# A change to a kernel

A Trainium2 kernel in Tile for eight cores. Each change is traced through the code before it is run; then its result is given, and at the end why.

## The inputs

From the reference program:

~~~python
kernel_name = 'mk_seq_postln_d1_jaxref_r4_5cb9ad'
_drawn_inputs = setup_float32
def setup_float32(seed: int=0):
    np.random.seed(seed)
    _w = jnp.asarray
    def _L0_attn_setup():
        import jax, jax.numpy as jnp
        import numpy as np
        B, S, E, H = (2, 512, 256, 16)
        D = E // H
        key = jax.random.key(0)
        ks = jax.random.split(key, 8)
        hidden_states = jax.random.normal(ks[0], (B, S, E), dtype=jnp.float32)
        Wq = jax.random.normal(ks[1], (E, E), dtype=jnp.float32) * 0.02
        Wk = jax.random.normal(ks[2], (E, E), dtype=jnp.float32) * 0.02
        Wv = jax.random.normal(ks[3], (E, E), dtype=jnp.float32) * 0.02
        bq = jnp.zeros((E,), jnp.float32)
        bk = jnp.zeros((E,), jnp.float32)
        bv = jnp.zeros((E,), jnp.float32)
        eye = jnp.eye(E, dtype=jnp.float32)
        Wfq = eye + jax.random.normal(ks[4], (E, E), dtype=jnp.float32) * 0.02
        Wfk = eye + jax.random.normal(ks[5], (E, E), dtype=jnp.float32) * 0.02
        bfq = jnp.zeros((E,), jnp.float32)
        bfk = jnp.zeros((E,), jnp.float32)
        return dict(hidden_states=hidden_states, Wq=Wq, bq=bq, Wk=Wk, bk=bk, Wv=Wv, bv=bv, Wfq=Wfq, bfq=bfq, Wfk=Wfk, bfk=bfk)
    _L0_attn_in = _L0_attn_setup()
    def _L0_ffn_setup():
        import jax, jax.numpy as jnp
        import numpy as np
        B, S, D, T = (4, 1024, 256, 8)
        key = jax.random.key(0)
        k1, k2, k3, k4 = jax.random.split(key, 4)
        x = jax.random.normal(k1, (B, S, D), dtype=jnp.float32)
        tile_sigs = jax.random.normal(k2, (T, D), dtype=jnp.float32)
        bound = 1.0 / np.sqrt(D)
        W = jax.random.uniform(k3, (T, D, D), minval=-bound, maxval=bound, dtype=jnp.float32)
        b = jax.random.uniform(k4, (T, D), minval=-bound, maxval=bound, dtype=jnp.float32)
        return {'x': x, 'tile_sigs': tile_sigs, 'W': W, 'b': b}
    _L0_ffn_in = _L0_ffn_setup()
    _d = {'L0_attn_hidden_states': _L0_attn_in['hidden_states'], 'L0_attn_Wq': _L0_attn_in['Wq'], 'L0_attn_bq': _L0_attn_in['bq'], 'L0_attn_Wk': _L0_attn_in['Wk'], 'L0_attn_bk': _L0_attn_in['bk'], 'L0_attn_Wv': _L0_attn_in['Wv'], 'L0_attn_bv': _L0_attn_in['bv'], 'L0_attn_Wfq': _L0_attn_in['Wfq'], 'L0_attn_bfq': _L0_attn_in['bfq'], 'L0_attn_Wfk': _L0_attn_in['Wfk'], 'L0_attn_bfk': _L0_attn_in['bfk'], 'L0_ffn_tile_sigs': _L0_ffn_in['tile_sigs'], 'L0_ffn_W': _L0_ffn_in['W'], 'L0_ffn_b': _L0_ffn_in['b']}
    _x0 = _d['L0_attn_hidden_states']
    _d['L0_attn_hidden_states'] = jax.random.normal(jax.random.fold_in(jax.random.key(0), 1), (4, 1024, 256), dtype=_x0.dtype)
    del _x0
    return _d
def setup_float32(seed=0):
    import zlib
    import numpy as np
    out = dict(_drawn_inputs(seed))
    spreads = {'L0_attn_bq': (0.0, 0.8),
     'L0_attn_bk': (0.0, 0.723),
     'L0_attn_bv': (0.0, 0.1),
     'L0_attn_bfq': (0.0, 0.414),
     'L0_attn_bfk': (0.0, 0.8)}
    factors = {'L0_attn_Wq': 3.13, 'L0_attn_Wfq': 3.15}
    for name, (base, spread) in spreads.items():
        noise = np.random.default_rng([zlib.crc32(name.encode()), seed]).standard_normal(out[name].shape)
        drawn = base * np.exp(spread * noise) if base else spread * noise
        out[name] = jnp.asarray(drawn.astype(out[name].dtype))
    for name, factor in factors.items():
        out[name] = (out[name] * factor).astype(out[name].dtype)
    return out
def setup_inputs():
    return {k: jnp.asarray(v).astype(jnp.bfloat16) for k, v in setup_float32(0).items()}
~~~

## The kernel

This version passes the check below.

~~~python
from contextlib import ExitStack
import concourse.bass as bass
from concourse import mybir
from concourse.libnrt import PhysicalAddress, logical_to_physical_core_id
from concourse.replica_groups import get_dma_mask_from_physical
ACT = mybir.ActivationFunctionType
ALU = mybir.AluOpType
AX = mybir.AxisListType
ET = mybir.EngineType
F32 = mybir.dt.float32
BF = mybir.dt.bfloat16
U32 = mybir.dt.uint32
EPS = 1e-5
PSUM = bass.MemoryType.PSUM
GROUPS = [list(range(8))]
def input_shard_spec():
    return {"L0_attn_hidden_states": (("core_a", "core_b"), "hbm", None)}
def kernel(tc, ins, outs):
    nc = tc.nc
    x_d = ins["L0_attn_hidden_states"]
    out_d = outs[0]
    pe, dve, act, pool = nc.tensor, nc.vector, nc.scalar, nc.gpsimd
    with (
        tc.tile_pool(name="const", bufs=1) as cp,
        tc.tile_pool(name="small", bufs=4) as sp,
        tc.tile_pool(name="xmp", bufs=4) as xp,
        tc.tile_pool(name="ps", bufs=4, space=PSUM) as ps,
        ExitStack() as es,
    ):
        def bank(tag, shape, dt=F32):
            return ps.tile(shape, dt, name=tag, bufs={"b": 3, "c": 4, "s": 1}[tag])
        wfk = cp.tile([128, 2, 256], BF, name="wfk")
        wk = cp.tile([128, 2, 256], BF, name="wk")
        x = cp.tile([128, 4, 256], BF, name="x")
        wv = cp.tile([128, 2, 256], BF, name="wv")
        wfq = cp.tile([128, 2, 256], BF, name="wfq")
        wq = cp.tile([128, 2, 256], BF, name="wq")
        wx = cp.tile([128, 8, 2, 256], BF, name="wx")
        bcol = cp.tile([128, 2, 2], BF, name="bcol")
        browk = cp.tile([1, 256], BF, name="browk")
        browq = cp.tile([128, 256], BF, name="browq")
        sig = cp.tile([128, 256], BF, name="sig")
        bx = cp.tile([128, 2, 256], BF, name="bx")
        every = cp.tile([128, 8, 4, 256], BF, name="every")
        kvx = cp.tile([128, 2, 136], BF, name="kvx")
        ident = cp.tile([128, 128], BF, name="ident")
        ones = cp.tile([128, 256], BF, name="ones")
        biask = cp.tile([128, 256], BF, name="biask")
        biasq = cp.tile([128, 256], BF, name="biasq")
        biasv = cp.tile([128, 256], BF, name="biasv")
        dve.memset(ones[:], 1.0)
        dve.memset(sig[:], 0.0)
        dve.memset(browq[:], 0.0)
        dve.memset(biasv[:], 0.0)
        dve.memset(biask[:], 0.0)
        dve.memset(bx[:], 0.0)
        dve.memset(biasq[:], 0.0)
        rm = lambda n: ins[n][:, :].rearrange("(o p) m -> p o m", p=128)
        cm = lambda n: ins[n][:, :].rearrange("(p c) e -> p c e", c=2)
        xv = x_d[:, :, :].flatten().rearrange("(p j f) -> p j f", p=128, j=4)
        with tc.manual_schedule(engines={ET.Pool, ET.SP}):
            pool.memset(ident[:], 0.0)
            pool.affine_select(out=ident[:], in_=ident[:], compare_op=ALU.not_equal, fill=1.0, base=0, pattern=[[-1, 128]], channel_multiplier=1)
            pool.dma_start(out=browk[:], in_=ins["L0_attn_bfk"][:].unsqueeze(0))
            pool.dma_start(out=browq[0:1, :], in_=ins["L0_attn_bfq"][:].unsqueeze(0))
            pool.dma_start(out=bcol[:, :, 1], in_=ins["L0_attn_bq"][:].rearrange("(p c) -> p c", c=2))
            nc.scalar.preload_act_table_set("natural_log_exp_and_others")
            nc.sync.dma_start(out=wfk[:], in_=rm("L0_attn_Wfk"))
            nc.scalar.dma_start(out=x[:, 0:2], in_=xv[:, 0:2])
            nc.sync.dma_start(out=wk[:], in_=cm("L0_attn_Wk"))
            nc.scalar.dma_start(out=bcol[:, :, 0], in_=ins["L0_attn_bk"][:].rearrange("(p c) -> p c", c=2))
            nc.sync.dma_start(out=wv[:], in_=rm("L0_attn_Wv"))
            nc.scalar.dma_start(out=x[:, 2:4], in_=xv[:, 2:4])
            nc.sync.dma_start(out=wfq[:], in_=rm("L0_attn_Wfq"))
            nc.sync.dma_start(out=wq[:], in_=cm("L0_attn_Wq"))
            pool.dma_start(out=biasv[0:1, :], in_=ins["L0_attn_bv"][:].unsqueeze(0))
            pool.dma_start(out=sig[0:8, :], in_=ins["L0_ffn_tile_sigs"][:, :])
            pool.dma_start(out=bx[0:8, 0, :], in_=ins["L0_ffn_b"][:, :])
            pool.dma_start(out=bx[8:16, 1, :], in_=ins["L0_ffn_b"][:, :])
            for h in range(4):
                nc.sync.dma_start(
                    out=wx[:, 2 * h : 2 * h + 2], in_=ins["L0_ffn_W"][2 * h : 2 * h + 2, :, :].rearrange("t (c p) e -> p t c e", p=128)
                )
        cc = es.enter_context(tc.collective(replica_groups=GROUPS, shared_outs=[kvx[:], every[:]], sems=6))
        bm = cp.tile([128, 136], BF, name="bm")
        pool.memset(bm[:], 1.0)
        bmv = bm[:, 0:128].rearrange("p (h d) -> p h d", d=16)
        bm8 = bm[:, 128:136]
        pool.affine_select(out=bm8, in_=bm8, compare_op=ALU.is_ge, fill=0.0, base=0, pattern=[[-16, 8]], channel_multiplier=1)
        pool.affine_select(out=bm8, in_=bm8, compare_op=ALU.is_ge, fill=0.0, base=15, pattern=[[16, 8]], channel_multiplier=-1)
        pool.affine_select(out=bmv, in_=bmv, compare_op=ALU.is_ge, fill=0.0, base=0, pattern=[[-16, 8], [0, 16]], channel_multiplier=1)
        pool.affine_select(out=bmv, in_=bmv, compare_op=ALU.is_ge, fill=0.0, base=15, pattern=[[16, 8], [0, 16]], channel_multiplier=-1)
        iota8 = cp.tile([128, 8], F32, name="iota8")
        pool.iota(iota8[:], pattern=[[1, 8]], base=0, channel_multiplier=0, allow_small_or_imprecise_dtypes=True)
        ohp = cp.tile([128, 2, 128], BF, name="ohp")
        pool.memset(ohp[:], 0.0)
        epst = cp.tile([128, 1], F32, name="epst")
        inv256 = cp.tile([128, 1], BF, name="inv256")
        cen0 = cp.tile([128, 128], BF, name="cen0")
        cen1 = cp.tile([128, 128], BF, name="cen1")
        xT = cp.tile([128, 2, 512], BF, name="xT")
        wfkT = cp.tile([128, 2, 256], BF, name="wfkT")
        wfqT = cp.tile([128, 2, 256], BF, name="wfqT")
        rhsk = cp.tile([128, 2, 512], BF, name="rhsk")
        rhsq = cp.tile([128, 2, 256], BF, name="rhsq")
        ek = cp.tile([128, 4, 256], BF, name="ek")
        va = cp.tile([128, 4, 2, 136], BF, name="va")
        kvo = cp.tile([128, 2, 136], BF, name="kvo")
        eq = cp.tile([128, 4, 256], BF, name="eq")
        qT = cp.tile([128, 2, 512], BF, name="qT")
        sgn = cp.tile([128, 256], BF, name="sgn")
        sgnT = cp.tile([128, 2, 8], BF, name="sgnT")
        sgnc = cp.tile([128, 2, 8], BF, name="sgnc")
        attn = cp.tile([128, 4, 256], BF, name="attn")
        xcT = cp.tile([128, 4, 2, 128], BF, name="xcT")
        attnT = cp.tile([128, 2, 512], BF, name="attnT")
        it = cp.tile([128, 8, 128], BF, name="it")
        sq = cp.tile([128, 4, 2, 128], BF, name="sq")
        idxB = cp.tile([128, 512], BF, name="idxB")
        mk = cp.tile([128, 8, 512], BF, name="mk")
        oh = cp.tile([128, 2, 128], BF, name="oh")
        z = cp.tile([128, 4, 256], BF, name="z")
        cen = [cen0, cen1]
        def js(j):
            return slice(j * 128, (j + 1) * 128)
        def wT(tags, src, strided):
            split = len(tags) == 2
            p = [bank(t, [128, 256], BF) for t in tags] if split else bank(tags, [128, 2, 256], BF)
            for c in range(2):
                for o in range(2):
                    blk = src[:, o, bass.DynSlice(c, 128, 2)] if strided else src[:, o, js(c)]
                    pe.transpose(p[c][:, js(o)] if split else p[:, c, js(o)], blk, ident[:])
            return p
        def product(tags, w, wfT):
            split = len(tags) == 2
            p = [bank(t, [128, 256]) for t in tags] if split else bank(tags, [128, 2, 256])
            for i in range(2):
                for c in range(2):
                    pe.matmul(p[i][:] if split else p[:, i, :], w[:, c, js(i)], wfT[:, c, :], start=c == 0, stop=c == 1)
            return p
        def x_T(tag, h):
            p = bank(tag, [128, 2, 256], BF)
            for j in range(2):
                for c in range(2):
                    pe.transpose(p[:, c, js(j)], x[:, 2 * h + j, js(c)], ident[:])
            return p
        pk, nmk, zk, rz, pv_ = [None] * 4, [None] * 4, [None] * 4, [None] * 4, [None] * 4
        def k_mm(tag, j):
            pk[j] = bank(tag, [128, 256])
            for c in range(2):
                pe.matmul(pk[j][:], xT[:, c, js(j)], rhsk[:, c, 0:256], start=c == 0, stop=False)
            pe.matmul(pk[j][:], ones[:, 0:128], biask[:], start=False, stop=True)
        def v_mm(tag, *tiles):
            p = bank(tag, [128, len(tiles), 256])
            for i, j in enumerate(tiles):
                pv_[j] = p[:, i]
                for c in range(2):
                    pe.matmul(pv_[j], xT[:, c, js(j)], rhsk[:, c, 256:512], start=c == 0, stop=False)
                pe.matmul(pv_[j], ones[:, 0:128], biasv[:], start=False, stop=True)
        def k_max(j):
            nmk[j] = sp.tile([128, 1], F32, name="nmk")
            dve.tensor_reduce(nmk[j][:], pk[j][:], AX.X, ALU.max, negate=True)
        def k_exp(j):
            zk[j] = sp.tile([128, 1], F32, name="zk")
            act.activation(ek[:, j, :], pk[j][:], ACT.Exp, bias=nmk[j][:], accum_out=zk[j][:])
        def k_rz(j):
            rz[j] = sp.tile([128, 1], F32, name="rz")
            dve.reciprocal(rz[j][:], zk[j][:])
            pool.tensor_copy(va[:, j, :, 128:136], rz[j][:].unsqueeze(2).to_broadcast([128, 2, 8]))
        def v_scale(j):
            src = pv_[j].rearrange("p (g d) -> p g d", g=2)
            if j < 3:
                dve.tensor_scalar(va[:, j, :, 0:128], src, rz[j][:], None, ALU.mult)
            else:
                act.activation(va[:, j, :, 0:128], src, ACT.Copy, scale=rz[j][:])
        def kv_mm(kv, j):
            for g in range(2):
                pe.matmul(kv[:, g, :], ek[:, j, js(g)], va[:, j, g, :], start=j == 0 and g == 0, stop=j == 3 and g == 1)
        pq, nmq = [None] * 4, [None] * 4
        def q_mm(tag, j):
            pq[j] = bank(tag, [128, 256])
            for c in range(2):
                pe.matmul(pq[j][:], xT[:, c, js(j)], rhsq[:, c, :], start=c == 0, stop=False)
            pe.matmul(pq[j][:], ones[:, 0:128], biasq[:], start=False, stop=True)
        def q_max(j):
            nmq[j] = sp.tile([128, 1], F32, name="nmq")
            dve.tensor_reduce(nmq[j][:], pq[j][:], AX.X, ALU.max, negate=True)
        def q_exp(j):
            act.activation(eq[:, j, :], pq[j][:], ACT.Exp, bias=nmq[j][:])
        def q_T(j, eng):
            p = bank("b", [128, 2, 128], BF)
            for g in range(2):
                pe.transpose(p[:, g, :], eq[:, j, js(g)], ident[:])
            if eng == "v":
                dve.tensor_copy(qT[:, :, js(j)], p[:])
            else:
                act.copy(qT[:, :, js(j)], p[:])
        cx, xc = [None] * 4, [None] * 4
        def ctx(j, src):
            if src is kvo:
                cx[j] = bank("c", [128, 512])
            for g in range(2):
                pe.matmul(cx[j][:, 136 * g : 136 * g + 136], qT[:, g, js(j)], src[:, g, :], start=src is kvo and g == 0, stop=src is kvx and g == 1)
        def xc_x(j):
            xc[j] = bank("b", [128, 2, 128])
            for c in range(2):
                for i in range(2):
                    pe.matmul(xc[j][:, c, :], cen[c ^ i][:], xT[:, i, js(j)], start=i == 0 and c == 0, stop=False)
        def xc_attn(j):
            for c in range(2):
                for i in range(2):
                    pe.matmul(xc[j][:, c, :], cen[c ^ i][:], attnT[:, i, js(j)], start=False, stop=i == 1 and c == 1)
        def xc_out(j):
            act.copy(xcT[:, j], xc[j][:])
        def scores_x(j):
            for c in range(2):
                pe.matmul(cx[j][:, 272:280], xT[:, c, js(j)], sgnc[:, c, :], start=c == 0, stop=False)
        def scores_attn(j):
            for c in range(2):
                pe.matmul(cx[j][:, 272:280], attnT[:, c, js(j)], sgnc[:, c, :], start=False, stop=c == 1)
        aT = [None] * 4
        def attn_T(j):
            aT[j] = bank("b", [128, 2, 128], BF)
            for c in range(2):
                pe.transpose(aT[j][:, c, :], attn[:, j, js(c)], ident[:])
        def attn_evac(j):
            act.copy(attnT[:, :, js(j)], aT[j][:])
        rds = [None] * 4
        def attn_den(j):
            rds[j] = sp.tile([128, 2, 8], F32, name="rd")
            dve.reciprocal(rds[j][:], cx[j][:, 0:272].rearrange("p (g n) -> p g n", g=2)[:, :, 128:136])
        def attn_out(j):
            dve.tensor_tensor(
                attn[:, j, :].rearrange("p (g h d) -> p g h d", g=2, d=16),
                cx[j][:, 0:272].rearrange("p (g n) -> p g n", g=2)[:, :, 0:128].rearrange("p g (h d) -> p g h d", d=16),
                rds[j][:].unsqueeze(3).to_broadcast([128, 2, 8, 16]),
                ALU.mult,
            )
        mxs, mis, dis, stds, e2s, oh8s, vbs, lvs = ([None] * 4 for _ in range(8))
        def r_max(j):
            mxs[j] = sp.tile([128, 8], F32, name="mx")
            dve.max(mxs[j][:], cx[j][:, 272:280])
        def r_idx(j):
            mis[j] = sp.tile([128, 8], U32, name="mi")
            dve.max_index(mis[j][:], mxs[j][:], cx[j][:, 272:280])
        def r_diag(j):
            dis[j] = sp.tile([128, 1], BF, name="di")
            dve.tensor_copy(dis[j][:], mis[j][:, 0:1])
        def r_out(j):
            pi = bank("s", [128, 128])
            pe.matmul(pi[:], dis[j][:].to_broadcast([128, 128]), ident[:], start=True, stop=True)
            act.copy(idxB[:, js(j)], pi[:])
        def std(j):
            act.activation(sq[:, j], xcT[:, j], ACT.Square)
        def std_mm(h):
            vbs[h] = bank("s", [128, 2])
            for jj in range(2):
                for c in range(2):
                    pe.matmul(vbs[h][:, jj : jj + 1], sq[:, 2 * h + jj, c], inv256[:], start=c == 0, stop=c == 1)
        def std_ln(h):
            lvs[h] = sp.tile([128, 2], F32, name="lvB")
            act.activation(lvs[h][:], vbs[h][:], ACT.Ln, bias=epst[:])
            e2s[h] = sp.tile([128, 2], F32, name="e2")
            dve.tensor_scalar(e2s[h][:], vbs[h][:], EPS, EPS, ALU.add, ALU.mult)
        def std_out(h):
            stds[h] = sp.tile([128, 2], F32, name="std")
            act.activation(stds[h][:], lvs[h][:], ACT.Exp, scale=0.5)
        def idx_f(j):
            oh8s[j] = sp.tile([128, 1], F32, name="idxf")
            pool.tensor_copy(oh8s[j][:], mis[j][:, 0:1])
        def onehot(j):
            h, k = j // 2, j % 2
            pool.tensor_scalar(ohp[:, h, 8 * k : 8 * k + 8], iota8[:], oh8s[j][:], stds[h][:, k : k + 1], ALU.is_equal, ALU.mult)
        def onehot_T(h):
            p = bank("s", [128, 128], BF)
            pe.transpose(p[:], ohp[:, h], ident[:])
            act.copy(oh[:, h], p[:])
        def mask(j, t0, t1):
            n = t1 - t0
            dve.tensor_tensor(mk[:, t0:t1, js(j)], idxB[:, js(j)].unsqueeze(1).to_broadcast([128, n, 128]), it[:, t0:t1, :], ALU.is_equal)
        def masked(j, t, n):
            xm = xp.tile([128, n, 2, 128], BF, name=f"xm{n}", bufs=2 if n == 2 else 4)
            dve.tensor_tensor(
                xm[:],
                xcT[:, j].unsqueeze(1).to_broadcast([128, n, 2, 128]),
                mk[:, t : t + n, js(j)].unsqueeze(2).to_broadcast([128, n, 2, 128]),
                ALU.mult,
            )
            return j, t, n, xm
        pz = [None] * 4
        def ffn_begin(j):
            pz[j] = bank("c", [128, 256])
            for c in range(2):
                pe.matmul(pz[j][:, js(c)], xcT[:, j, c], ident[:], start=c == 0, stop=False)
        def ffn_expert(j, t, n, xm, lo=0, hi=None):
            for k in range(lo, n if hi is None else hi):
                for c in range(2):
                    pe.matmul(pz[j][:], xm[:, k, c], wx[:, t + k, c, :], start=False, stop=False)
        def ffn_end(j):
            pe.matmul(pz[j][:], oh[:, j // 2], bx[:, j % 2], start=False, stop=True)
        sts, mvs, nms, rss = [None] * 4, [None] * 4, [None] * 4, [None] * 4
        def ln2_st(j):
            sts[j] = sp.tile([128, 6], F32, name="st2")
            dve.bn_stats(sts[j][:], pz[j][:])
        def ln2_aggr(j):
            mvs[j] = sp.tile([128, 2], F32, name="mv2")
            dve.bn_aggr(mvs[j][:], sts[j][:])
        def ln2_neg(j):
            nms[j] = sp.tile([128, 1], F32, name="nm2")
            dve.tensor_scalar(nms[j][:], mvs[j][:, 0:1], -1.0, None, ALU.mult)
        def ln2_rstd(j):
            lv = sp.tile([128, 1], F32, name="lv")
            act.activation(lv[:], mvs[j][:, 1:2], ACT.Ln, bias=e2s[j // 2][:, j % 2 : j % 2 + 1])
            rss[j] = sp.tile([128, 1], F32, name="rs2")
            act.activation(rss[j][:], lv[:], ACT.Exp, scale=-0.5)
        def ln2_out(j):
            if j >= 2:
                dve.tensor_scalar(z[:, j], pz[j][:], mvs[j][:, 0:1], rss[j][:], ALU.subtract, ALU.mult)
            else:
                nmr = sp.tile([128, 1], F32, name="nmr")
                act.activation(nmr[:], nms[j][:], ACT.Copy, scale=rss[j][:])
                act.activation(z[:, j], pz[j][:], ACT.Identity, scale=rss[j][:], bias=nmr[:])
        def mask_pool(j, t0, t1):
            for t in range(t0, t1):
                pool.tensor_scalar(mk[:, t, js(j)], idxB[:, js(j)], float(t), None, ALU.is_equal)
        out_v = out_d[:, :, :].flatten().rearrange("(r p j f) -> p r j f", r=8, p=128, j=4)
        with tc.manual_schedule(engines={ET.PE, ET.DVE, ET.Activation, ET.Pool}):
            dve.memset(inv256[:], 1.0 / 256)
            dve.memset(cen1[:], -1.0 / 256)
            dve.memset(epst[:], EPS)
            dve.tensor_tensor(cen0[:], ident[:], cen1[:], ALU.add)
            junk = bank("c", [128, 512])
            for _ in range(8):
                pe.matmul(junk[:, 0:256], ones[:, 0:128], ones[:], start=True, stop=True)
            p = wT("bb", wfk, True)
            dve.tensor_copy(wfkT[:, 0], p[0][:])
            act.copy(wfkT[:, 1], p[1][:])
            px = x_T("c", 0)
            dve.tensor_copy(xT[:, :, 0:256], px[:])
            p = product("bb", wk, wfkT)
            dve.tensor_copy(rhsk[:, 0, 0:256], p[0][:])
            act.copy(rhsk[:, 1, 0:256], p[1][:])
            pb = bank("c", [128, 256])
            for c in range(2):
                pe.matmul(pb[:], bcol[:, c, 0:1].to_broadcast([128, 128]), wfkT[:, c, :], start=c == 0, stop=c == 1)
            dve.tensor_tensor(biask[0:1, :], pb[0:1, :], browk[:], ALU.add)
            pvt = wT("c", wv, False)
            act.copy(rhsk[:, :, 256:512], pvt[:])
            px = x_T("b", 1)
            dve.tensor_copy(xT[:, :, 256:512], px[:])
            pwq = wT("c", wfq, True)
            act.copy(wfqT[:], pwq[:])
            k_mm("b", 0)
            k_mm("c", 1)
            k_mm("b", 2)
            k_mm("c", 3)
            for j in range(4):
                k_max(j)
                k_exp(j)
            v_mm("s", 0, 1)
            pqw = product("c", wq, wfqT)
            v_mm("b", 2)
            v_mm("c", 3)
            k_rz(0)
            k_rz(1)
            v_scale(0)
            k_rz(2)
            v_scale(1)
            k_rz(3)
            v_scale(2)
            act.copy(rhsq[:], pqw[:])
            v_scale(3)
            pqb = bank("c", [128, 256])
            pe.matmul(pqb[:], ones[:, 0:128], browq[:], start=True, stop=False)
            for c in range(2):
                pe.matmul(pqb[:], bcol[:, c, 1:2].to_broadcast([128, 128]), wfqT[:, c, :], start=False, stop=c == 1)
            act.copy(biasq[0:1, :], pqb[0:1, :])
            act.sign(sgn[:], sig[:])
            misc = bank("s", [128, 2, 2, 8])
            pgs, pg = misc[:, 0], misc[:, 1]
            kv = bank("b", [128, 2, 136])
            for j in range(4):
                kv_mm(kv, j)
            q_mm("c", 0)
            for c in range(2):
                pe.matmul(pgs[:, c, :], sgn[:, js(c)], ident[:, 0:8], start=True, stop=True)
            q_mm("c", 1)
            q_mm("c", 2)
            dve.tensor_tensor(kvo[:], kv[:], bm[:].unsqueeze(1).to_broadcast([128, 2, 136]), ALU.mult)
            q_max(0)
            q_exp(0)
            dve.tensor_copy(sgnT[:], pgs)
            s_kv = cc.sems[5]
            for arm in tc.SwitchCoreId([ET.Pool], n=128):
                me = arm.logical % 8
                peer = logical_to_physical_core_id(arm.logical - me + (me ^ 1), arm.node_id_4)
                pa = PhysicalAddress.from_phys(peer, node_id=arm.node_id_4)
                mask_ = get_dma_mask_from_physical(arm.pa.phys, peer)
                cc.remote_dma(kvx[:], kvo[:], remote_sem=s_kv, pid=pa.pnc, routing_id=pa.rid, dma_engine_mask=mask_)
            cc.wait_inc(s_kv, 16, acquire=[kvx[:]])
            pool.tensor_copy(it[:], iota8[:].unsqueeze(2).to_broadcast([128, 8, 128]))
            for c in range(2):
                for i in range(2):
                    pe.matmul(pg[:, c, :], cen[c ^ i][:], sgnT[:, i, :], start=i == 0, stop=i == 1)
            q_max(1)
            q_exp(1)
            q_max(2)
            q_exp(2)
            q_T(0, "v")
            q_mm("c", 3)
            dve.tensor_copy(sgnc[:, :, 0:8], pg)
            q_max(3)
            q_exp(3)
            q_T(1, "v")
            ctx(0, kvo)
            q_T(2, "a")
            ctx(0, kvx)
            scores_x(0)
            ctx(1, kvo)
            ctx(1, kvx)
            scores_x(1)
            q_T(3, "a")
            xc_x(0)
            attn_den(0)
            attn_out(0)
            attn_den(1)
            attn_out(1)
            attn_T(0)
            attn_evac(0)
            ctx(2, kvo)
            ctx(2, kvx)
            scores_x(2)
            scores_attn(0)
            xc_attn(0)
            xc_out(0)
            r_max(0)
            attn_den(2)
            r_idx(0)
            attn_T(1)
            attn_evac(1)
            r_diag(0)
            ctx(3, kvo)
            ctx(3, kvx)
            scores_x(3)
            r_out(0)
            xc_x(1)
            scores_attn(1)
            xc_attn(1)
            xc_out(1)
            ffn_begin(0)
            attn_out(2)
            r_max(1)
            mask_pool(0, 6, 8)
            mask(0, 0, 2)
            r_idx(1)
            m = masked(0, 0, 2)
            r_diag(1)
            attn_T(2)
            attn_evac(2)
            ffn_expert(*m)
            mask(0, 2, 6)
            m = masked(0, 2, 2)
            attn_den(3)
            r_out(1)
            xc_x(2)
            scores_attn(2)
            xc_attn(2)
            xc_out(2)
            std(0)
            std(1)
            idx_f(0)
            idx_f(1)
            mask_pool(1, 4, 8)
            ffn_expert(*m)
            m = masked(0, 4, 4)
            attn_out(3)
            r_max(2)
            ffn_expert(*m)
            r_idx(2)
            mask(1, 0, 4)
            r_diag(2)
            m = masked(1, 0, 4)
            attn_T(3)
            xc_x(3)
            attn_evac(3)
            std_mm(0)
            std_ln(0)
            ffn_begin(1)
            scores_attn(3)
            xc_attn(3)
            xc_out(3)
            r_out(2)
            std_out(0)
            std(2)
            ffn_expert(*m)
            r_max(3)
            m = masked(1, 4, 4)
            r_idx(3)
            mask(2, 0, 2)
            r_diag(3)
            onehot(0)
            onehot(1)
            mask_pool(2, 6, 8)
            r_out(3)
            onehot_T(0)
            std(3)
            mask(2, 2, 4)
            ffn_expert(*m)
            m = masked(2, 0, 4)
            ffn_end(0)
            std_mm(1)
            std_ln(1)
            std_out(1)
            ffn_begin(2)
            mask(2, 4, 6)
            for j in (2, 3):
                idx_f(j)
                onehot(j)
            ffn_expert(*m)
            m = masked(2, 4, 4)
            ffn_end(1)
            ffn_expert(*m, 0, 3)
            mask(3, 0, 4)
            ln2_st(0)
            mask(3, 4, 8)
            ln2_aggr(0)
            ln2_rstd(0)
            ln2_neg(0)
            onehot_T(1)
            ffn_expert(*m, 3, 4)
            ln2_out(0)
            m = masked(3, 0, 4)
            ffn_begin(3)
            ffn_expert(*m, 0, 1)
            ffn_end(2)
            ffn_expert(*m, 1, 4)
            ln2_st(1)
            ln2_aggr(1)
            ln2_rstd(1)
            m = masked(3, 4, 4)
            ln2_neg(1)
            ln2_out(1)
            ffn_expert(*m)
            ffn_end(3)
            ln2_st(2)
            ln2_aggr(2)
            ln2_rstd(2)
            ln2_out(2)
            ln2_st(3)
            ln2_aggr(3)
            ln2_rstd(3)
            ln2_out(3)
            pieces = [(0, 128, 0), (0, 128, 1), (0, 128, 2), (0, 64, 3), (64, 128, 3)]
            for arm in tc.SwitchCoreId([ET.Pool, ET.SP], n=128):
                me = arm.logical % 8
                base = arm.logical - me
                phys = [logical_to_physical_core_id(base + r, arm.node_id_4) for r in range(8)]
                if me:
                    pa = PhysicalAddress.from_phys(phys[0], node_id=arm.node_id_4)
                    mask_ = get_dma_mask_from_physical(phys[me], phys[0])
                    for i, (lo, hi, j) in enumerate(pieces):
                        cc.remote_dma(every[lo:hi, me, j], z[lo:hi, j], remote_sem=cc.sems[i], pid=pa.pnc, routing_id=pa.rid, dma_engine_mask=mask_)
                else:
                    inc = sum(bin(get_dma_mask_from_physical(phys[r], phys[0])).count("1") for r in range(1, 8))
                    for i, (lo, hi, j) in enumerate(pieces):
                        cc.wait_inc(cc.sems[i], inc, acquire=[every[lo:hi, 1:8, j]])
                        if lo == 0:
                            nc.sync.dma_start(out=out_v[:, 0, j], in_=z[:, j])
                        nc.sync.dma_start(out=out_v[lo:hi, 1:8, j], in_=every[lo:hi, 1:8, j])
~~~

## The check

Each version is built for the chip and then run in the instruction-level simulator with its race detector on. The run must end, and the outputs must be finite and agree with the reference within bounds. A version can fail by a data race, a semaphore race, a deadlock, NaN or inf, wrong values, a read of memory that it has not written, or a refusal by the build. The simulator fills memory that was never written with NaN and refuses most reads of bytes that still belong to an earlier tile. Tile gives a tile its slot at its first write; tiles of one tag take their slots in the order in which the code first writes them, while other ready work may be reordered; a deadlock over slots is found when the kernel is built.

## Change 1, to the kernel above

~~~diff
--- before.py
+++ after.py
@@ -253,13 +253,14 @@
         def std(j):
             act.activation(sq[:, j], xcT[:, j], ACT.Square)
         def std_mm(h):
-            vbs[h] = bank("s", [128, 2])
+            vbs[h] = bank("b", [128, 2])
             for jj in range(2):
                 for c in range(2):
                     pe.matmul(vbs[h][:, jj : jj + 1], sq[:, 2 * h + jj, c], inv256[:], start=c == 0, stop=c == 1)
         def std_ln(h):
             lvs[h] = sp.tile([128, 2], F32, name="lvB")
             act.activation(lvs[h][:], vbs[h][:], ACT.Ln, bias=epst[:])
+        def eps2(h):
             e2s[h] = sp.tile([128, 2], F32, name="e2")
             dve.tensor_scalar(e2s[h][:], vbs[h][:], EPS, EPS, ALU.add, ALU.mult)
         def std_out(h):
@@ -449,16 +450,16 @@
             xc_out(1)
             ffn_begin(0)
             attn_out(2)
-            r_max(1)
             mask_pool(0, 6, 8)
             mask(0, 0, 2)
+            r_max(1)
+            m = masked(0, 0, 2)
             r_idx(1)
-            m = masked(0, 0, 2)
-            r_diag(1)
             attn_T(2)
             attn_evac(2)
             ffn_expert(*m)
             mask(0, 2, 6)
+            r_diag(1)
             m = masked(0, 2, 2)
             attn_den(3)
             r_out(1)
@@ -470,16 +471,16 @@
             std(1)
             idx_f(0)
             idx_f(1)
-            mask_pool(1, 4, 8)
+            mask_pool(1, 5, 8)
             ffn_expert(*m)
             m = masked(0, 4, 4)
             attn_out(3)
             r_max(2)
             ffn_expert(*m)
+            mask(1, 0, 5)
             r_idx(2)
-            mask(1, 0, 4)
+            m = masked(1, 0, 4)
             r_diag(2)
-            m = masked(1, 0, 4)
             attn_T(3)
             xc_x(3)
             attn_evac(3)
@@ -489,57 +490,60 @@
             scores_attn(3)
             xc_attn(3)
             xc_out(3)
+            std_out(0)
             r_out(2)
-            std_out(0)
             std(2)
             ffn_expert(*m)
+            m = masked(1, 4, 4)
+            eps2(0)
             r_max(3)
-            m = masked(1, 4, 4)
+            mask(2, 0, 4)
             r_idx(3)
-            mask(2, 0, 2)
+            m2 = masked(2, 0, 4)
             r_diag(3)
             onehot(0)
             onehot(1)
             mask_pool(2, 6, 8)
             r_out(3)
-            onehot_T(0)
             std(3)
-            mask(2, 2, 4)
             ffn_expert(*m)
-            m = masked(2, 0, 4)
-            ffn_end(0)
+            m = m2
+            mask(2, 4, 6)
             std_mm(1)
             std_ln(1)
             std_out(1)
             ffn_begin(2)
-            mask(2, 4, 6)
+            onehot_T(0)
             for j in (2, 3):
                 idx_f(j)
                 onehot(j)
-            ffn_expert(*m)
-            m = masked(2, 4, 4)
+            ffn_expert(*m, 0, 2)
+            ffn_end(0)
             ffn_end(1)
-            ffn_expert(*m, 0, 3)
+            ffn_expert(*m, 2, 4)
+            m2 = masked(2, 4, 4)
+            ln2_st(0)
+            ffn_expert(*m2, 0, 3)
             mask(3, 0, 4)
-            ln2_st(0)
-            mask(3, 4, 8)
             ln2_aggr(0)
             ln2_rstd(0)
+            ln2_st(1)
             ln2_neg(0)
+            ln2_out(0)
+            ln2_aggr(1)
+            ln2_rstd(1)
+            m = masked(3, 0, 4)
+            ln2_neg(1)
+            mask(3, 4, 8)
+            eps2(1)
             onehot_T(1)
-            ffn_expert(*m, 3, 4)
-            ln2_out(0)
-            m = masked(3, 0, 4)
+            ffn_expert(*m2, 3, 4)
+            ln2_out(1)
             ffn_begin(3)
             ffn_expert(*m, 0, 1)
             ffn_end(2)
             ffn_expert(*m, 1, 4)
-            ln2_st(1)
-            ln2_aggr(1)
-            ln2_rstd(1)
             m = masked(3, 4, 4)
-            ln2_neg(1)
-            ln2_out(1)
             ffn_expert(*m)
             ffn_end(3)
             ln2_st(2)
~~~

### Trace

1. The diff, hunk by hunk.
 - `std_mm`: `vbs[h]` moves from tag "s" (1 slot) to tag "b" (3 slots). The `e2` arithmetic leaves `std_ln` for a new `eps2(h)`.
 - Around `attn_out(2)`: `r_max(1)`, `r_idx(1)` and `r_diag(1)` slip later among `mask(0,0,2)`, `masked(0,0,2)` and `mask(0,2,6)`.
 - Tile 1 masks: Pool writes experts 5..7 instead of 4..7 and DVE writes 0..4. `r_idx(2)` and `r_diag(2)` move.
 - Tail: `std_out(0)` precedes `r_out(2)`; `eps2(0)` and `eps2(1)` are placed; `masked(2,0,4)` goes into `m2`; `onehot_T(0)`, `ffn_end(0)`, `ffn_end(1)`, the `ln2_*` calls of tiles 0 and 1, and the tile 2 and 3 masks are reordered. No semaphore, collective or output line changes.

2. Tag "b" slots. From `xc_x(0)` the first writes run xc0, aT0, aT1, xc1, aT2, xc2, aT3, xc3, vb0, vb1. With 3 slots, vb0 takes the slot of xc2 and vb1 that of aT3. Is either still held? xc2 is last read by `act.copy(xcT[:, j], xc[j][:])` in `xc_out(2)`. Before it ACT has `attn_evac(2)`, and PE has `xc_attn(2)` ahead of `std_mm(0)`. aT3 is last read by `attn_evac(3)`, ahead of `std_ln(0)` on ACT. Neither reader depends on `std_mm`. The total stays 3 + 4 + 1 = 8 banks, so the move costs no PSUM. No later "b" tile waits for vb0 or vb1, so the delayed `eps2` readers block nobody.

3. Tag "s", one slot, from `misc` on: `misc`, pi0, pi1, pi2, pi3, the `onehot_T(0)` tile, the `onehot_T(1)` tile. Each `r_out` evacuates with `act.copy(idxB[:, js(j)], pi[:])` in the same call, and `onehot_T` copies out at once. `misc` is last read by `dve.tensor_copy(sgnc[:, :, 0:8], pg)`, long before `r_out(0)`. The chain is shorter than before.

4. Two accumulation groups in one vb bank. `std_mm` starts column 0 with c=0, adds c=1, then starts column 1. The second start clears the written-bits of the whole bank, but column 0 has finished and clearing leaves data intact, as the Trainium skill says of `first_mm`. Both columns survive.

5. ACT and DVE both read the vb bank: `ACT.Ln` of `vbs[h]` and `dve.tensor_scalar(e2s[h][:], vbs[h][:], ...)`. Could they collide, now that `eps2` is called later? Tile tracks accesses of two engines to one bank of a tile and serializes them. `eps2(0)` is traced after `std_ln(0)`, and `eps2(1)` after `std_ln(1)`. The only cost is a wait on ACT's Ln. Neither Ln waits on a DVE instruction behind `eps2`: `std_ln(0)` needs `std_mm(0)`, hence `std(0)` and `std(1)`; `std_ln(1)` needs `std(2)` and `std(3)`.

6. Is `e2s` bound and written before use? `ln2_rstd(j)` takes `e2s[j // 2]`. For j=0 and 1 that is `eps2(0)`, called just after `masked(1,4,4)`. For j=2 and 3 it is `eps2(1)`, after `mask(3,4,8)` and before `ln2_st(2)`. `std_out(h)` reads only `lvs`. All names are bound.

7. Mask coverage.
 - Tile 0: DVE 0..1, DVE 2..5, Pool 6..7; `masked(0,0,2)` follows `mask(0,0,2)`, and `masked(0,2,2)` follows `mask(0,2,6)`.
 - Tile 1: `mask(1,0,5)` gives 0..4 and Pool 5..7, so `masked(1,4,4)` finds expert 4 from DVE.
 - Tile 2: `mask(2,0,4)` precedes `masked(2,0,4)`; `mask(2,4,6)` and Pool 6..7 precede `masked(2,4,4)`.
 - Tile 3: 0..3 precede `masked(3,0,4)`, and `mask(3,4,8)` precedes `masked(3,4,4)`.
 The sets are disjoint and complete, and 5 is a legal count of `it`.

8. Is any expert lost or doubled through `m` and `m2`? The calls give (0,0,2), (0,2,2), (0,4,4), (1,0,4), (1,4,4). After `m = m2`, tile 2's first half goes as 0..1 and then 2..3. `m2 = masked(2,4,4)` goes as 0..2 and then 3. `m = masked(3,0,4)` goes as 0 and then 1..3, followed by (3,4,4). The line `ffn_expert(*m2, 3, 4)` still sees the tile 2 tuple, because tile 3 was put in `m`. Each expert is used once per tile.

9. The xm4 slots: A=(0,4), B=(1,0), C=(1,4), D=(2,0), E=(2,4), F=(3,0), G=(3,4). E waits for A's matmuls, F for B's, G for C's. D now sits on DVE before `r_diag(3)` and takes the fourth, unused slot. A, B and C have all been consumed on PE before `ffn_begin(2)`. Only C needs care: PE reaches `ffn_expert` of C after `r_out(3)`, which needs `r_diag(3)`; that is on DVE before E, F and G. No cycle.

10. DVE waiting through ACT and PE: `mask(2,0,4)` needs `idxB` tile 2. PE's `r_out(2)` needs `r_diag(2)`, earlier on DVE. ACT runs `xc_out(3)`, `std_out(0)`, then the copy. Their inputs come from `attn_out(3)`, also earlier. `r_out(1)` similarly needs `r_diag(1)`, which follows `mask(0,2,6)`; that mask needs only `idxB` tile 0. Closed by order.

11. Tag "c": pz1 takes cx1's bank, pz2 cx2's, pz3 cx3's. The last reads are `r_idx(1)`, `r_idx(2)`, `r_idx(3)`. `r_idx(3)` waits on `scores_attn(3)`, which PE issues after `ffn_begin(1)`. `ffn_begin(1)` needs only `r_idx(1)`, well earlier. The `idx_f` reads are of SBUF `mis`.

12. Tail order. `onehot_T(0)` follows Pool's `onehot(0)` and `onehot(1)`, which need `std_out(0)`; `ffn_end(0)` and `ffn_end(1)` follow `oh[:,0]`. `ln2_st(0)` on DVE follows E; PE's path to `ffn_end(0)` needs D, not E. `ln2_st(1)` needs `ffn_end(1)`, issued before PE waits for E. `ln2_out(0)` needs `ln2_neg(0)`, whose predecessor `ln2_st(1)` does not depend on ACT's `ln2_out(0)`. `onehot_T(1)` needs `onehot(2)` and `onehot(3)`, whose `stds[1]` comes from `std_out(1)`, earlier on ACT. `ffn_end(2)` follows it. All pz groups stay in separate banks, each stopped before its `ln2_st`.

13. The riskiest new access is the late `eps2` read of a vb bank under tag "b". It closes because no "b" tile is allocated after vb1 and `e2s` is filled before each `ln2_rstd`. Arithmetic is unchanged apart from ordering. The forecast is a pass.

Verdict before the run: it passes the check (chance of passing: 92 in 100).

### Result

The version passed the check.

## Why change 1 passed

A near version deadlocked:

~~~text
concourse.bass_interp.DeadlockException: Deadlock detected!
Tile s_761 (needed by I-762, InstMatmult from kernel.py::277) is waiting for a slot of tag 's' (without tag= or offset=, a tile's tag is its name) of pool 'ps' (bufs=1); all of that tag's slots are held by s_749.
If the tiles on a line above must be live at the same time, raise bufs= for their tag or give some of them another tag.
Core 0, ins I-763, InstTensorCopy from kernel.py::278 deadlocked waiting for instruction I-762, InstMatmult from kernel.py::277 to complete in instruction I-763
[cut]
~~~

From that version to this one:

~~~diff
--- before.py
+++ after.py
@@ -254,5 +254,5 @@
             act.activation(sq[:, j], xcT[:, j], ACT.Square)
         def std_mm(h):
-            vbs[h] = bank("s", [128, 2])
+            vbs[h] = bank("b", [128, 2])
             for jj in range(2):
                 for c in range(2):
~~~

The easiest place to break is how long a variance bank stays held. `eps2(1)` now runs on DVE after `ln2_st(0)`, so `vbs[1]` is held until late. `bank("b", [128, 2])` keeps this right: after `std_mm(1)` the code allocates no further "b" tile, so nothing waits for that slot. The two variance tiles themselves reuse slots whose last readers, `xc_out(2)` and `attn_evac(3)`, come earlier on ACT.

The near version kept `bank("s", [128, 2])`, and `"s": 1` gives that tag one slot. Its message says a matmult tile of tag 's' waits for a slot held by s_749. Counted from the hunk headers, line 277 is the transpose of `onehot_T` and line 278 its `act.copy(oh[:, h], p[:])`. The numbers from s_749 to I-763 match `std_mm(1)` to `onehot_T(0)` one by one: a tile with four matmuls, two tiles with one activation each, a "c" tile with two matmuls, then the tile of the transpose. So s_749 is `vbs[1]`.

The code then closes a circle. `onehot_T(0)` needs the slot, which is freed only after `eps2(1)`. On DVE that stands behind `ln2_st(0)`, which needs `ffn_end(0)`, which reads `oh` from `onehot_T(0)`. In the kernel before the change, the `e2s` arithmetic stood in `std_ln`, ahead of `ln2_st(0)`, and `onehot_T(0)` was called ahead of `std_mm(1)`, so its tile did not wait for `vbs[1]`.

The deciding rule, that a tile waits while all slots of its tag are held, comes from the message; the order comes from the code.

The trace in hindsight. The forecast was right. Step 2 decided it: "No later "b" tile waits for vb0 or vb1", with step 12 following the chain from `onehot_T(0)` through `ffn_end(0)` to `ln2_st(0)`. The trace did not show that the old tag would have closed a circle there.

Two uses of "only" are false, without effect. Step 10, "that mask needs only `idxB` tile 0": `mask` also reads `it`. Step 11, "`ffn_begin(1)` needs only `r_idx(1)`": it also reads `xcT`, written by `xc_out(1)`, and `ident`. All are produced earlier. Step 10 also says of `xc_out(3)` and `std_out(0)` that "Their inputs come from `attn_out(3)`". That holds for `xc_out(3)` alone: `std_out(0)` reads `lvs[0]`, which goes back through `std_mm(0)` to `xcT` of tiles 0 and 1 and so to `attn_out(0)` and `attn_out(1)`. These are earlier on DVE still, so the conclusion stands.

The pass settles, for the simulator, the slot reuse of steps 2, 9 and 11 and the mask coverage of step 7. The chip is not run.

To carry over. When a read of a PSUM tile is moved later on an engine whose order `tc.manual_schedule` fixes, follow the next tile of the same tag: if that tile's result feeds an instruction ahead of the moved read on its engine, a one-slot tag deadlocks, so check that the tile's tag has no such successor.
